# A change to a kernel

A Trainium2 kernel in raw Bass. Each change is traced through the code before it is run; then its result is given, and at the end why.

## The inputs

From the reference program:

~~~python
kernel_name = 'mk_xattn_ffn_d1_seqx_r4_8ee709'
~~~

The reference program's inputs, by name, type and shape:

~~~text
x: float32 [1, 2048, 256]
ctx_1024: float32 [1, 1601, 256]
mask_BxS2_ik0: int32 [1, 1601]
L0_xattn_Wq: float32 [256, 256]
L0_xattn_Wk: float32 [256, 256]
L0_xattn_Wv: float32 [256, 256]
L0_xattn_Wo: float32 [256, 256]
L0_xattn_Wg: float32 [256, 256]
L0_xattn_bg: float32 [256]
L0_ffn_gate_w: float32 [256, 8]
L0_ffn_w1: float32 [8, 256, 128]
L0_ffn_w2: float32 [8, 128, 256]
L0_ffn_w3: float32 [8, 256, 128]
~~~

## The kernel

This version passes the check below. Parts that the changes do not touch are left out, as marked.

~~~python
from contextlib import ExitStack
import numpy as np
import concourse.bass as bass
from concourse import mybir
F32 = mybir.dt.float32
BF16 = mybir.dt.bfloat16
F32R = mybir.dt.float32r
I32 = mybir.dt.int32
ALU = mybir.AluOpType
ACT = mybir.ActivationFunctionType
AX_X = mybir.AxisListType.X
P = 128
TOK, KEYS, D, H, DK = 2048, 1601, 256, 16, 16
E, HID = 8, 128
CH = 512
NC = TOK // CH
TPC = CH // P
NT = TOK // P
KT = (KEYS + P - 1) // P
KD = D // P
KP = 1602
G = H // 4
O_BANK = 7
ORDER = (1, 2, 3, 0)
POS = {c: p for p, c in enumerate(ORDER)}
NSLOT = 2
MASKED = -(2.0 ** 99)
FLOOR = -1.0e20
TINY = 1.0e-30
PASS = 1 / 2.4
READ_ACT, READ_DVE, SIGNAL, DRAIN = 50, 65, 30, 170
RELOAD, SWITCH, HOP, LOAD, PIECE = 107, 110, 2500, 9000, 3000
SPREAD = 0.6
AHEAD = 1000
TOLERANCE = 100
MOST = {"st": 3, "mx": 5}
PATIENCE = {"turn": 1000, "route": 3000, "project": 6000, "weights": 0, "feed": 4000}
EPS = 1e-5
VW = DK + 1
Y_BANKS = (5, 6)
Q_PARTS = (0, 0, 1)
HALF = P // 2
K_PARTS = (0, 1, 0)
HP = H // 2
GP = 2
ROW_MASK = len(Q_PARTS) * DK
ROW_MAX = HALF - 2
ROWS = HALF
KEYS_OF = ((0, 1), (2,), (3,), ())
FIRST_M = (1, 0, 0, 0)
FIRST_TILE = (0, 8, 12, KT, KT)
ARRIVE = {"x": 5500, "wk": 6800, "wq": 8000, "wv": 12000, "wg": 18000, "ctx": (6800, 8500, 20000, 22000)}
def key_tiles(c):
    return min(TPC * (c + 1), KT)
def key_rows(j):
    return min(P, KEYS - P * j)
def chunk_keys(c):
    return min(CH, KEYS - CH * c)
def unit_width(n, j):
    return CH - max(0, P * (j - TPC * ORDER[n // G]))
def max_pieces(n):
    c, out = ORDER[n // G], []
    for qt in range(TPC):
        i = TPC * c + qt
        seen = min(P * (i + 1), KEYS)
        spans = [(0, min(seen, CH))]
        if seen > CH:
            pieces = -(-(seen - CH) // CH)
            width = -(-(seen - CH) // (2 * pieces)) * 2
            spans += [(min(CH + width * k, seen - width), width) for k in range(pieces)]
        for slot, (k0, w) in enumerate(spans):
            for h in range(4):
                out.append((qt, h, k0, w, i < KT and k0 + w == seen, slot))
    return out
def mate(e):
    return (*e[:-1], e[-1] + 1)
def early(e):
    return POS[e[3]] == 0 if e[1] == "q" else e[3] in KEYS_OF[0]
def fast(e):
    return early(e) and e[2] == 0
def on_dve(e):
    return e[0] == "norm" and e[1] == 0 and POS[e[2]] == 0
def projections(p):
    c = ORDER[p]
    norm = [("bn", 0, c), ("stat", 0, c), ("norm", 0, c)]
    turn = [("xT0", c, 0), ("xT0", c, 1)]
    gate = [("gate", c, 0), ("gate", c, 1)]
    values = [("v", t) for t in range(FIRST_TILE[p], FIRST_TILE[p + 1])]
    if p == 0:
        select = {(w, k): [("sel", w, k, pair) for pair in range(4)] for w, k in (("k", 0), ("k", 1), ("q", c))}
        return [*norm, ("kq", "k", 0, 0), ("kq", "k", 0, 1), *select["k", 0], *turn, *select["k", 1], ("kq", "q", 0, c),
                ("kq", "k", 1, 0), *select["q", c], ("kq", "k", 1, 1), ("kload", p), ("kq", "q", 1, c), ("qload", p), *values, *gate]
    steps = [*norm]
    for k in KEYS_OF[p]:
        steps += [("kq", "k", 0, k), ("kq", "k", 1, k), ("kload", p)]
    half = len(values) // 2
    return [*steps, *values[:half], *turn, ("kq", "q", 0, c), ("kq", "q", 1, c), ("qload", p), *values[half:], *gate, ("sigmoid", c)]
def router(c):
    return [("gT", c, 0), ("gT", c, 1), ("wo", c, 0), ("wo", c, 1), ("bn", 1, c), ("stat", 1, c),
            ("norm", 1, c), ("xT1", c, 0), ("xT1", c, 1), ("logits", c), ("rexp", c), ("rank0", c), ("rank1", c),
            ("rank", c), ("sT", c)]
# ... lines 102 to 117 left out
def finish(c):
    return [(kind, c, part) for part in range(2) for kind in ("yT", "out")]
def consumer(e):
    kind = e[0]
    if kind == "kq":
        return "dve" if early(e) else "act"
    if kind == "sel":
        return ("act", "dve")[e[3] % 2]
    if kind in ("v", "xT0", "st", "mT", "sT"):
        return "act"
    if kind in ("gT", "xT1"):
        return "act" if POS[e[1]] < NC - 1 else "dve"
    return "dve" if kind in ("gate", "mx", "oT", "wo", "logits", "a", "b", "yT") else None
def pe_time(e):
    kind = e[0]
    if kind == "kq":
        return 8 * PASS * (chunk_keys(e[3]) if e[1] == "k" else CH)
    if kind == "st":
        return PASS * unit_width(e[2], e[3]) + 25
    if kind == "mx":
        return PASS * max_pieces(e[1])[e[2]][3] + 25
    if kind == "pv":
        return 4 * PASS * unit_width(e[2], e[3]) + 60
    return {"sel": 460, "v": 860, "gate": 1720, "wo": 1720, "xT0": 450, "xT1": 450, "gT": 450, "oT": 450, "sT": 450, "mT": 230,
            "logits": 900, "a": 1380, "b": 1380, "y": 1400, "yT": 500}.get(kind, 0)
def read_time(e):
    kind, per = e[0], (1 / 1.2, READ_ACT) if consumer(e) == "act" else (1 / 0.96, READ_DVE)
    if kind == "kq":
        return (2 if consumer(e) == "act" else 1) * (per[0] * (chunk_keys(e[3]) if e[1] == "k" else CH) + per[1])
    if kind == "st":
        return per[0] * unit_width(e[2], e[3]) + per[1]
    if kind == "mx":
        return per[0] * max_pieces(e[1])[e[2]][3] + per[1]
    if kind in ("v", "logits"):
        return per[0] * D + per[1]
    return per[0] * CH + per[1] + (450 if kind == "oT" else 90 if kind in ("a", "b", "wo", "gate", "yT") else 0)
ALONE = {"bn": ("dve", 750), "stat": ("dve", 1350), "mred": ("dve", 170),
# ... lines 155 to 157 left out
THEN = {"stat": 1050, "mred": 1100, "mT": 2300, "xs": 2300, "ws": 2700, "h": 1200, "hl": 1200, "gm": 750, "norm": 2100}
def make_plan():
# ... lines 160 to 163 left out
    values = []
# ... lines 165 to 181 left out
    }
    total = sum(pe_time(("mx", n, k)) for n in range(NC * G) for k in range(pieces[n]))
    share = [sum(pe_time(("mx", n, k)) for n in range(G * p, G * (p + 1)) for k in range(pieces[n])) / total for p in range(NC)]
    due, before = {}, 0.0
    for p in range(2, NC):
        steps = projections(p)
        before += share[p - 2]
        for i, e in enumerate(steps):
            due[e] = before + share[p - 1] * SPREAD * i / len(steps)
    plan, places, done, others = [], {}, {}, {"pool": [(9500.0, -1, ("v_ones",))], "sp": []}
    lane, last, column, seen = [0.0, 0.0], 0.0, False, 0.0
    free = {"act": 0.0, "dve": 0.0, "pool": 0.0}
    bank_free, bank_user = [0.0] * 8, [None] * 8
    loaded, norm, stage_free, kq_count, kq_index = 0.0, None, [0.0, 0.0], 0, {}
    def all_st(n):
        return [("st", last_unit[n], n, key_tiles(ORDER[n // G]) - 1, h) for h in range(4)]
    def needs(e):
        kind = e[0]
        if kind in ("bn", "stat", "norm"):
# ... lines 201 to 249 left out
        if kind in ("logits", "rexp", "rank0", "rank1", "rank", "sT"):
# ... lines 251 to 265 left out
        if kind in ("a", "b"):
# ... lines 267 to 281 left out
    def arrival(e):
        kind = e[0]
        if kind == "bn" and not e[1]:
            return ARRIVE["x"] if POS[e[2]] == 0 else 20000
        if kind == "kq":
            return ARRIVE["ctx"][e[3]] if e[1] == "k" else ARRIVE["wq"]
        return {"v": ARRIVE["wv"], "gate": ARRIVE["wg"]}.get(kind, 0)
    def start(e):
# ... lines 290 to 293 left out
        at = max([done[d] for d in needs(e)], default=0.0)
        at = max(at, arrival(e))
# ... lines 296 to 300 left out
            at = max(at, stage_free[kq_count % 2] - pe_time(e))
        if e[0] in ("st", "mx"):
            at = max(at, lane[half(e)], last + 4)
        else:
            at = max(at, *lane)
        if e[0] in ("st", "mx"):
            at = max(at, *lane)
        if consumer(e):
            at = max(at, sorted(bank_free[b] for b in banks(e))[1 if e[0] in ("st", "mx") else 0] + SIGNAL)
        if e[0] in MOST:
            most = MOST[e[0]] if "maxima" in streams else 6
            held = sorted((bank_free[b] for b in range(7) if bank_user[b] and bank_user[b][0] == e[0]), reverse=True)
            if len(held) >= most - 1:
                at = max(at, held[most - 2] + SIGNAL)
        if column != (e[0] == "pv"):
            at += SWITCH
        return at
    def banks(e):
        return range(5) if feeding else range(7)
    def serve(engine, at, cost):
        free[engine] = max(free[engine], at) + cost
        return free[engine]
    def on_pool(e, at):
        begin = max(free["pool"], at)
        others["pool"].append((begin, len(plan), e))
        return serve("pool", at, THEN[e[0]])
    def on_sp(e, at):
        others["sp"].append((at, len(plan), e))
    def alone(e, at):
        nonlocal loaded
        kind = e[0]
        if kind in ALONE:
# ... lines 333 to 335 left out
        if kind in THEN:
            at = on_pool(e, at) + 60
        elif kind in ("kload", "qload"):
# ... lines 339 to 344 left out
        elif kind in ("prologue_end", "out"):
# ... lines 346 to 351 left out
        kind = e[0]
        if kind == "bn":
            norm = e[1:]
        elif kind in ("xT0", "xT1") and e[2] == 1:
# ... lines 356 to 361 left out
        idle = at > max(last, *lane) + 1
        end = at + pe_time(e) + (RELOAD if idle else 0)
        if kind in ("st", "mx"):
# ... lines 365 to 369 left out
        done[e] = end + DRAIN
        engine = consumer(e)
# ... lines 372 to 407 left out
    def deadline(name, e, at):
        if name == "maxima" and e[1] >= G * (NC - 1):
            return first_at[e] + 5000
        if name in ("scores", "maxima") and consumer(e) and e[0] != "mT":
            return free[consumer(e)] - pe_time(e) - DRAIN - (AHEAD if name == "scores" else 0)
        if name == "values" and e[0] == "pv":
            more = sum(len(g) for g in streams["scores"] if g[0][1] <= e[1] + 1) if "scores" in streams else 0
            return free["act"] + more * 476 - pe_time(e) - 400
        if name == "project" and loads_made < 4:
            return first_at[e] + 500
        return first_at[e] + PATIENCE.get(name, 0)
# ... lines 419 to 436 left out
        _, name, e, at = best
        both = (e, mate(e)) if e[0] in ("st", "mx") else (e,)
        for one in both:
# ... lines 440 to 447 left out
        for one in both:
            put(one, at)
    return plan, units, places, {k: [e for _, _, e in sorted(v)] for k, v in others.items()}
def half(e):
    return (e[4] if e[0] == "st" else max_pieces(e[1])[e[2]][1]) % 2 if e[0] in ("st", "mx") else 0
def build(nc, x, ctx_t, mask, wq_t, wk_t, wv_t, wo_t, wg_t, bg, gate_w, w1, w2, w3, out):
    plan, units, places, others = make_plan()
    item_at = {}
    for engine in ("act", "dve"):
# ... lines 457 to 473 left out
    with ExitStack() as ctx:
        def sb(name, shape, dt, stack=ctx):
            return stack.enter_context(nc.sbuf_tensor(name, shape, dt))
        def sem(name):
            return ctx.enter_context(nc.semaphore(name))
        def scratch(name, shape, dt):
            return nc.dram_tensor(name, shape, dt, kind="Internal").ap()
# ... lines 481 to 488 left out
        vaug = sb("vaug", [P, KT * H * VW + 16], F32)
        kaug0 = sb("kaug0", [P, HP, CH], F32R)
        probs = sb("probs", [P, NSLOT, 4, CH], F32)
# ... lines 492 to 503 left out
        ident = sb("ident", [P, P], F32)
        eye_b = sb("eye_b", [P, 3, P], BF16)
        tri_b = sb("tri_b", [P, 3, P], BF16)
        lower = sb("lower", [P, E, E], F32)
# ... lines 508 to 516 left out
        minus_half = sb("minus_half", [P, TPC], F32)
# ... lines 518 to 546 left out
        h_lo = sb("h_lo", [P, 2, CH], F32R)
        words = probs[:, :, :, :].rearrange("p s h q -> p (s h q)")
        y_sb = words[:, 0:4 * CH].rearrange("p (s a q) -> p s a q", s=2, a=KD)
        idle_rows = qaug[:, 1, :, :].rearrange("p h q -> p (h q)")
        aug_rows = idle_rows[0:ROWS - ROW_MASK, 0:KP]
        ones_all = idle_rows[:, KP:KP + CH]
        sel = idle_rows[:, KP + CH:KP + 2 * CH].rearrange("p (s j) -> p s j", s=4)
        mark = idle_rows[:, KP + 2 * CH:KP + 2 * CH + 2 * P].rearrange("p (s j) -> p s j", s=2)
        mask_i = words[:, 0:KEYS].bitcast(I32)
        scale_bc = qaug[:, 0, :, :].bitcast(F32)
        vflat = vaug[:, 0:KT * H * VW].rearrange("p (t h w) -> p t h w", t=KT, h=H)
        ident_b = eye_b[:, 1, :]
        psum = {i: ctx.enter_context(nc.psum_tensor(f"bank{i}", [P, CH], F32)) for i in range(8)}
        def bank_of(e):
            return psum[places[e][0]]
        def keys_at(b, rows, hp, k0, w):
            side = kaug0[b:b + rows, hp, k0:k0 + w] if k0 < CH else kaug1[b:b + rows, hp, k0 - CH:k0 - CH + w]
            return side
        def made(e):
            return (act_full if consumer(e) == "act" else dve_full), item_at[e] + 1
        def taken(e):
            return (act_read if consumer(e) == "act" else dve_read), item_at[e] + 1
        ld = {k: sem(f"ld_{k}") for k in ("wk", "wq", "wv", "wg", "bg", "wo", "gw", "mask", "w1", "w3", "w2")}
        ld_ctx = [sem(f"ld_ctx{i}") for i in range(NC)]
        ld_x = [sem(f"ld_x{i}") for i in range(NC)]
        consts = sem("consts")
        aug_src = sem("aug_src")
        spot_ready = sem("spot_ready")
        sel_ready = sem("sel_ready")
        aug_k = sem("aug_k")
        aug_q = sem("aug_q")
        v_ones = sem("v_ones")
        pmax_set = sem("pmax_set")
        bias_ready = sem("bias_ready")
        act_full = sem("act_full")
        act_read = sem("act_read")
        dve_full = sem("dve_full")
        dve_read = sem("dve_read")
        hi_ready = sem("hi_ready")
        lo_ready = sem("lo_ready")
        parts_out = [sem(f"parts_out{i}") for i in range(2)]
        k_landed = [sem(f"k_landed{i}") for i in range(NC)]
        q_landed = [sem(f"q_landed{i}") for i in range(NC)]
        var_ready = sem("var_ready")
        rstd_ready = sem("rstd_ready")
# ... lines 592 to 618 left out
        def xn_user(i):
            second, c = next(k for k, at in norm_at.items() if at == i)
            return ("xT1" if second else "xT0", c, 1)
        def sel_dst(e):
            _, what, c, pair = e
            if what == "q":
                return qaug[:, 0, pair, :]
            return kaug0[:, pair, :] if c == 0 else kaug1[:, pair, CH * (c - 1):CH * c]
        def lower_part(engine, e):
            i, (_, what, m, c) = kq_at[e], e
            w = min(CH, KEYS - CH * c) if what == "k" else CH
            parts = stage[i % 2]
            engine.wait_ge(hi_ready, i + 1)
            if consumer(e) == "act":
                engine.wait_ge(*taken(e))
            left = rest[:, 0:w] if consumer(e) == "act" else bank_of(e)[:, 0:w]
            return engine.tensor_tensor(parts[:, 1, 0:w], left, parts[:, 0, 0:w], ALU.subtract)
        def lower_made(e):
            if consumer(e) == "dve":
                return taken(e)
            return lo_ready, sum(1 for other, i in kq_at.items() if consumer(other) == "act" and i <= kq_at[e])
        def parts_left(e):
            i = kq_at[e]
            return parts_out[i % 2], 16 * sum(1 for o, k in kq_at.items() if not fast(o) and k % 2 == i % 2 and k <= i)
        @block.sync
        def _(sp):
            def tiles(w):
                return w.rearrange("(a p) n -> p a n", p=P)
            def keys_in(c):
                k0, k1 = CH * c, min(CH * (c + 1), KEYS)
                sp.dma_start(ctx_sb[:, :, k0:k1], tiles(ctx_t)[:, :, k0:k1]).then_inc(ld_ctx[c], 16)
            def weights_in(name, dst, src):
                sp.dma_start(dst[:, :, :], tiles(src)).then_inc(ld[name], 16)
            def rows_in(c):
                xv = x.rearrange("(t p) d -> p t d", p=P)
                sp.dma_start(x_sb[:, TPC * c:TPC * (c + 1), :], xv[:, TPC * c:TPC * (c + 1), :]).then_inc(ld_x[c], 16)
            weights_in("wk", wk_sb, wk_t)
            keys_in(0)
            keys_in(1)
            sp.wait_ge(ld_ctx[0], 16)
            weights_in("wv", wv_sb, wv_t)
            sp.wait_ge(aug_src, 1)
            sp.wait_ge(bias_ready, 1)
            for half in range(2):
                b, above = HALF * half + ROW_MASK, HALF * (half + 1)
                for dst, k0, w in ((kaug0[b:above, 4:HP, :], 0, CH), (kaug1[b:above, 4:HP, :], CH, KP - CH),
                                   (kaug1[b:above, 0:4, CH:KP - CH], 2 * CH, KP - 2 * CH)):
                    sp.dma_start(dst.bitcast(F32), aug_rows[:, k0:k0 + w].bitcast(F32).unsqueeze(1).to_broadcast([above - b, 4, w])).then_inc(aug_k, 16)
            weights_in("wg", wg_sb, wg_t)
            keys_in(2)
            rows_in(ORDER[1])
            keys_in(3)
# ... lines 671 to 674 left out
            for e in others["sp"]:
                kind = e[0]
                if kind == "kq":
                    i, (_, what, m, c) = kq_at[e], e
                    w = min(CH, KEYS - CH * c) if what == "k" else CH
                    parts = k_parts if what == "k" else q_parts
                    sp.wait_ge(hi_ready, i + 1)
                    sp.wait_ge(*lower_made(e))
                    sp.dma_start(parts[:, P * m:P * (m + 1), CH * c:CH * c + w].rearrange("a p q -> p a q"),
                                 stage[i % 2][:, :, 0:w].bitcast(F32)).then_inc(parts_out[i % 2], 16)
                elif kind in ("kload", "qload"):
                    p, what = e[1], kind[0]
                    chunks = KEYS_OF[p] if what == "k" else (ORDER[p],)
                    for c in chunks:
                        for m in range(FIRST_M[p], 2):
                            sp.wait_ge(*parts_left(("kq", what, m, c)))
                    if what == "q" and p == 1:
                        sp.wait_ge(aug_k, 96)
                        sp.wait_ge(aug_q, 32)
                        sp.wait_ge(*made(last_sel))
                    if what == "q" and p < 2:
                        sp.wait_ge(*taken(("sel", "q", ORDER[0], 0)))
                        heads = 4 if p == 0 else HP
                        for half in range(2):
# ... lines 699 to 705 left out
                    for r in range(len(Q_PARTS)):
                        for half in range(2):
                            b = HALF * half + DK * r
                            for c in chunks:
# ... lines 710 to 717 left out
                                sp.dma_start(dst.bitcast(F32), src.rearrange("(h b d) q -> b d h q", b=2, d=DK)[half][:, hp0:HP]
                                             ).then_inc((k_landed if what == "k" else q_landed)[p], 16)
                elif kind == "prologue_end":
                    for engine in ("act", "dve"):
                        sp.wait_ge(*taken(early_of[engine]))
                    for s in range(2):
                        sp.wait_ge(*parts_left([o for o in kq_list if not fast(o) and kq_at[o] % 2 == s][-1]))
                    for part, name, src in ((0, "w1", w1), (1, "w3", w3)):
                        dst = w_sb[:, :, part, :].rearrange("p e (a h) -> p e a h", a=KD)
                        for a in range(KD):
                            sp.dma_start(dst[:, :, a, :], src[:, P * a:P * (a + 1), :].rearrange("e p h -> p e h")
                                         ).then_inc(ld[name], 16)
                    sp.dma_start(w_sb[:, :, 2, :], w2.rearrange("e h d -> h e d")).then_inc(ld["w2"], 16)
                elif kind == "sT":
                    c = e[1]
# ... lines 733 to 744 left out
                elif kind == "out":
                    _, c, part = e
                    t0 = TPC * c + 2 * part
                    sp.wait_ge(*taken(("yT", c, part)))
                    sp.dma_start(out.rearrange("(t p) d -> p t d", p=P)[:, t0:t0 + 2, :], x_sb[:, t0:t0 + 2, :]).then_inc(out_done, 16)
            sp.wait_ge(out_done, 32 * NC)
        @block.gpsimd
        def _(pool):
            def select(dst, src, pattern, base, mult, op, fill):
                return pool.affine_select(out=dst, in_=src, compare_op=op, fill=fill, base=base,
                                          pattern=pattern, channel_multiplier=mult)
            pool.memset(aug_rows.bitcast(F32), 1.0).then_inc(aug_src, 1)
            pool.memset(ones_all.bitcast(F32), 1.0).then_inc(aug_src, 1)
            pool.memset(ident[:, :], 0.0).then_inc(consts, 1)
            pool.memset(minus_half[:, :], -0.5).then_inc(consts, 1)
            pool.memset(sel[:, :, :].bitcast(F32), 0.0).then_inc(sel_ready, 1)
            pool.memset(mark[:, :, :].bitcast(F32), 0.0).then_inc(sel_ready, 1)
            pool.wait_ge(consts, 2)
            select(ident[:, :], ident[:, :], [[-1, P]], 0, 1, ALU.not_equal, 1.0).then_inc(consts, 1)
            marks = mark[:, :, :].bitcast(F32).rearrange("p a (b r) -> p a b r", b=2)
            pool.wait_ge(sel_ready, 2)
            pool.memset(marks[:, 0, :, ROW_MASK:ROW_MASK + 1], 1.0).then_inc(sel_ready, 1)
            pool.memset(marks[:, 1, :, ROW_MASK + 1:ROWS], 1.0).then_inc(sel_ready, 1)
            pool.wait_ge(spot_ready, 1)
            places_of = sel[:, :, :].rearrange("p s (b r d) -> p s b r d", b=2, r=HALF // DK)
            own = spot[:, :].rearrange("p (b d) -> p b d", b=2)
            for s, parts in ((0, K_PARTS), (2, Q_PARTS)):
                for part in range(2):
                    for r in (r for r in range(len(parts)) if parts[r] == part):
                        pool.tensor_copy(places_of[:, s + part, :, r, :], own).then_inc(sel_ready, 1)
            pool.memset(eye_b[:, :, :], 0.0).then_inc(consts, 1)
            pool.memset(tri_b[:, :, :], 0.0).then_inc(consts, 1)
            pool.memset(lower[:, :, :], 1.0).then_inc(consts, 1)
            pool.wait_ge(consts, 6)
            for i in range(3):
                select(eye_b[:, i, :], eye_b[:, i, :], [[-1, P]], HALF * (i - 1), 1, ALU.not_equal, 1.0).then_inc(consts, 1)
                select(tri_b[:, i, :], tri_b[:, i, :], [[-1, P]], HALF * (i - 1), 1, ALU.is_ge, MASKED).then_inc(consts, 1)
            select(lower[:, :, :], lower[:, :, :], [[1, E], [-1, E]], 0, 0, ALU.is_gt, 0.0).then_inc(consts, 1)
            norms = 0
            for e in others["pool"]:
                kind = e[0]
                if kind == "v_ones":
                    pool.memset(vaug[:, :], 1.0).then_inc(v_ones, 1)
                elif kind == "stat":
                    norms += 1
                    pool.wait_ge(var_ready, norms)
                    if norms > 1:
                        pool.wait_ge(xn_ready, norms - 1)
                    pool.tensor_tensor(rstd[:, :], var_e[:, :], minus_half[:, :], ALU.pow).then_inc(rstd_ready, 1)
                elif kind == "norm":
                    _, second, c = e
                    i = norm_at[(second, c)]
                    pool.wait_ge(rstd_ready, i + 1)
                    if i:
                        pool.wait_ge(*made(xn_user(i - 1)))
                    for t in range(TPC):
                        last = pool.tensor_scalar(xn_sb[:, t, :], x_sb[:, TPC * c + t, :], stat2[:, t, 0:1],
                                                  rstd[:, t:t + 1], ALU.subtract, ALU.mult)
                    last.then_inc(xn_ready, 1)
# ... lines 804 to 811 left out
                elif kind == "ws":
                    ex = e[1]
                    if ex == 0:
                        for name, times in (("w1", KD), ("w3", KD), ("w2", 1)):
                            pool.wait_ge(ld[name], 16 * times)
                        pool.wait_ge(*made(last_st[last_unit[keys_done]]))
                        pool.wait_ge(*made(last_mx[keys_done]))
# ... lines 819 to 821 left out
                elif kind == "h":
                    i = feed_at[e[1:]]
                    pool.wait_ge(silu_done, i + 1)
                    pool.wait_ge(*taken(("b", *e[1:])))
                    pool.tensor_tensor(v_sb[:, i % 2, :], u_sb[i % 2][:, :], v_sb[:, i % 2, :], ALU.mult).then_inc(h_ready, 1)
                elif kind == "hl":
                    i = feed_at[e[1:]]
                    pool.wait_ge(h_hi_ready, i + 1)
                    pool.tensor_tensor(h_lo[:, i % 2, :], v_sb[:, i % 2, :], h_hi[:, i % 2, :].bitcast(F32), ALU.subtract).then_inc(h_lo_ready, 1)
                elif kind == "mred":
# ... lines 832 to 835 left out
                    if n >= 2:
                        pool.wait_ge(*taken(("mT", n - 2)))
                    pool.tensor_scalar(nmax[:, s, :], rmax[:, s, :], FLOOR, -1.0, ALU.max, ALU.mult).then_inc(nm_step, 1)
                    pool.wait_ge(nm_step, 2 * n + 1)
                    pool.tensor_copy(nmax_b[:, s, :, :, 0, :], view).then_inc(nm_step, 1)
# ... lines 841 to 851 left out
                elif kind == "gm":
# ... lines 853 to 855 left out
                    view = att_sb[:, :, 64 * g:64 * (g + 1)]
                    pool.wait_ge(*taken(("oT", n)))
                    pool.wait_ge(gate_ready, p + 1)
                    pool.tensor_tensor(view, view,
                                       gate_sb[:, c, :].rearrange("p (t d) -> p t d", t=TPC)[:, :, 64 * g:64 * (g + 1)],
                                       ALU.mult).then_inc(gated, 1)
        @block.scalar
        def _(act):
# ... lines 864 to 866 left out
            for pair in range(4):
                act.dma_start(mask_i[32 * pair:32 * pair + 1, :], mask).then_inc(ld["mask"], 16)
            act.dma_start(wq_sb[:, :, :], wq_t.rearrange("(a p) n -> p a n", p=P)).then_inc(ld["wq"], 16)
            act.dma_start(bg_sb[:, :], bg.partition_broadcast(P)).then_inc(ld["bg"], 16)
            for e in plan:
# ... lines 872 to 919 left out
                elif kind == "sigmoid":
                    for c in ORDER[0:2] if POS[e[1]] == 1 else (e[1],):
                        act.wait_ge(*taken(("gate", c, 1)))
                        act.activation(gate_sb[:, c, :], gate_sb[:, c, :], ACT.Sigmoid).then_inc(gate_ready, 1)
                elif kind == "ocopy":
                    n = e[1]
                    act.wait_ge(pv_done, last_unit[n] + 1)
                    if n >= 1:
                        act.wait_ge(*made(("oT", n - 1)))
                    act.activation(o_sb[:, :], psum[O_BANK][:, :], ACT.Copy).then_inc(o_copied, 1)
                elif kind == "st":
                    _, u, n, j, h = e
# ... lines 932 to 957 left out
                elif kind == "xs":
                    c = e[1]
                    act.wait_ge(*taken(("xT1", c, 1)))
                    if POS[c] == 0:
                        act.wait_ge(*made(last_st[last_unit[keys_done]]))
# ... lines 963 to 972 left out
                elif kind == "ycopy":
# ... lines 974 to 978 left out
                    for a in range(KD):
                        act.activation(y_sb[:, POS[c] % 2, a, :], psum[Y_BANKS[a]][:, :], ACT.Copy).then_inc(y_copied, 1)
                elif kind == "hl":
                    _, c, ex = e
# ... lines 983 to 986 left out
                    act.activation(h_hi[:, i % 2, :], v_sb[:, i % 2, :], ACT.Copy).then_inc(h_hi_ready, 1)
        @block.vector
        def _(dve):
            steps = [0]
            def step(ins):
                ins.then_inc(dve_step, 1)
                steps[0] += 1
                dve.wait_ge(dve_step, steps[0])
            dve.memset(pmax[:, :, :, :, :], MASKED).then_inc(pmax_set, 1)
            dve.wait_ge(pmax_set, 1)
            dve.wait_ge(ld["mask"], 64)
            dve.wait_ge(aug_src, 2)
            for pair in range(4):
                row, w = 32 * pair, 2 * CH if pair else KEYS
                dve.tensor_scalar(idle_rows[row:row + 1, 0:w], mask_i[row:row + 1, 0:w], 0, MASKED,
                                  ALU.is_equal, ALU.mult).then_inc(bias_ready, 1)
            dve.wait_ge(consts, 3)
            dve.tensor_reduce(spot[:, :], ident[:, :].rearrange("p (a j) -> p j a", a=4), AX_X, ALU.add).then_inc(spot_ready, 1)
            norms = 0
            for e in plan:
                kind = e[0]
                if consumer(e) == "dve":
                    dve.wait_ge(*made(e))
                    bank = bank_of(e)
                if kind == "kq" and consumer(e) == "dve":
                    lower_part(dve, e).then_inc(dve_read, 1)
                elif kind == "sel" and consumer(e) == "dve":
                    dve.tensor_copy(sel_dst(e), bank[:, :]).then_inc(dve_read, 1)
                elif kind == "bn":
# ... lines 1016 to 1018 left out
                    else:
                        dve.wait_ge(*taken(("wo", c, 1)))
                    for t in (0, 1):
                        last = dve.bn_stats(stat6[:, t, :], x_sb[:, TPC * c + t, :])
# ... lines 1023 to 1032 left out
                    step(last)
                    dve.tensor_scalar(var_e[:, :], stat2[:, :, 1], EPS, None, ALU.add).then_inc(var_ready, 1)
                elif kind == "norm" and on_dve(e):
                    c = e[2]
                    dve.wait_ge(rstd_ready, 1)
                    for t in range(TPC):
                        last = dve.tensor_scalar(xn_sb[:, t, :], x_sb[:, TPC * c + t, :], stat2[:, t, 0:1],
                                                 rstd[:, t:t + 1], ALU.subtract, ALU.mult)
                    last.then_inc(xn_ready, 1)
                elif kind == "xT1" and consumer(e) == "dve":
                    _, c, half = e
                    dve.wait_ge(gated, G * (POS[c] + 1))
                    dst = gate_sb[:, c, :].rearrange("p (a t q) -> p t a q", a=KD, q=P)[:, 2 * half:2 * half + 2, :, :]
                    dve.tensor_copy(dst, bank[:, :].rearrange("p (t a q) -> p t a q", t=2, a=KD)).then_inc(dve_read, 1)
                elif kind == "gT" and consumer(e) == "dve":
                    _, c, half = e
                    dve.wait_ge(*made(("wo", ORDER[POS[c] - 1], 1)))
                    dst = att_t[:, :, :].rearrange("p a (t q) -> p t a q", q=P)[:, 2 * half:2 * half + 2, :, :]
                    dve.tensor_copy(dst, bank[:, :].rearrange("p (t a q) -> p t a q", t=2, a=KD)).then_inc(dve_read, 1)
                elif kind == "gate":
                    _, c, half = e
                    if (POS[c], half) == (0, 0):
                        dve.wait_ge(ld["bg"], 16)
                    dve.tensor_tensor(gate_sb[:, c, CH * half:CH * (half + 1)].rearrange("p (t d) -> p t d", t=2),
                                      bank[:, :].rearrange("p (t d) -> p t d", t=2),
                                      bg_sb[:, :].unsqueeze(1).to_broadcast([P, 2, D]), ALU.add).then_inc(dve_read, 1)
                elif kind == "mx":
                    _, n, k = e
                    qt, h, k0, w, _, slot = max_pieces(n)[k]
                    dve.tensor_reduce(pmax[:, n % 2, qt, h, slot:slot + 1], bank[:, 0:w], AX_X,
                                      ALU.max).then_inc(dve_read, 1)
                elif kind == "mred":
                    n = e[1]
# ... lines 1066 to 1068 left out
                    dve.tensor_reduce(rmax[:, n % 2, :], pmax[:, n % 2, :, :, :].rearrange("p t h k -> p (t h) k"), AX_X,
                                      ALU.max).then_inc(mx_reduced, 1)
                elif kind == "oT":
                    n = e[1]
# ... lines 1073 to 1076 left out
                    if g == 0 and p:
                        dve.wait_ge(*made(("gT", ORDER[p - 1], 1)))
                    dve.tensor_tensor(att_sb[:, :, 64 * g:64 * (g + 1)].rearrange("p t (h d) -> p t h d", h=4),
                                      view[:, :, :, 0:DK], rinv[:, :, :].unsqueeze(3).to_broadcast([P, TPC, 4, DK]),
                                      ALU.mult).then_inc(dve_read, 1)
                elif kind == "wo":
                    _, c, half = e
# ... lines 1084 to 1103 left out
                elif kind == "rank1":
                    c = e[1]
                    dve.wait_ge(*made(("wo", c, 1)))
                    four = [P, TPC, E, E]
                    other = r_prob[:, :, :].unsqueeze(2).to_broadcast(four)
                    own = r_prob[:, :, :].unsqueeze(3).to_broadcast(four)
                    dve.tensor_tensor(r_gt[:, :, :, :], other, own, ALU.is_gt).then_inc(dve_step, 1)
                    dve.tensor_tensor(r_eq[:, :, :, :], other, own, ALU.is_equal).then_inc(dve_step, 1)
                    steps[0] += 2
                    dve.wait_ge(dve_step, steps[0])
                elif kind == "rank":
                    c = e[1]
                    four = [P, TPC, E, E]
                    dve.wait_ge(consts, 13)
                    step(dve.tensor_tensor(r_eq[:, :, :, :], r_eq[:, :, :, :],
                                           lower[:, :, :].unsqueeze(1).to_broadcast(four), ALU.mult))
                    step(dve.tensor_tensor(r_gt[:, :, :, :], r_gt[:, :, :, :], r_eq[:, :, :, :], ALU.add))
                    step(dve.tensor_reduce(r_rank[:, :, :], r_gt[:, :, :, :], AX_X, ALU.add))
                    if POS[c]:
                        dve.wait_ge(*made(("sT", ORDER[POS[c] - 1])))
                    dve.scalar_tensor_tensor(out=scale_sb[:, :, :], in0=r_rank[:, :, :], scalar=1.5,
                                             in1=r_prob[:, :, :], op0=ALU.is_lt, op1=ALU.mult).then_inc(scale_ready, 1)
                elif kind == "a":
                    _, c, ex = e
                    i = feed_at[(c, ex)]
                    dve.wait_ge(s_landed[ex], 16 * (POS[c] + 1))
                    if i >= 2:
                        dve.wait_ge(h_ready, i - 1)
                    dve.tensor_tensor(u_sb[i % 2][:, :], bank[:, :], scale_bc[:, ex, :], ALU.mult).then_inc(dve_read, 1)
                elif kind == "b":
                    _, c, ex = e
                    i = feed_at[(c, ex)]
                    if i >= 2:
                        dve.wait_ge(h_lo_ready, i - 1)
                    dve.tensor_tensor(v_sb[:, i % 2, :], bank[:, :], scale_bc[:, ex, :], ALU.mult).then_inc(dve_read, 1)
                elif kind == "yT":
                    _, c, part = e
# ... lines 1141 to 1144 left out
        def _(pe):
            def make(e):
                was = places[e][1]
                if was:
                    pe.wait_ge(*taken(was))
                return bank_of(e)
            def contract(dst, lhs, rhs):
                for a in range(KD):
                    last = pe.matmul(dst, lhs(a), rhs(a), start=(a == 0), stop=(a == KD - 1))
                return last
            for e in plan:
                kind = e[0]
                if kind == "kq":
                    _, what, m, c = e
                    w = min(CH, KEYS - CH * c) if what == "k" else CH
                    if what == "k":
                        if c == 0:
                            pe.wait_ge(ld["wk"], 16)
                        pe.wait_ge(ld_ctx[c], 16)
                        wt, moving = wk_sb, ctx_sb[:, :, CH * c:CH * c + w]
                    else:
                        if POS[c] == 0:
                            pe.wait_ge(ld["wq"], 16)
                        pe.wait_ge(*taken(("xT0", c, 1)))
                        wt, moving = wq_sb, xn_t[:, :, :]
                    bank = make(e)
                    contract(bank[:, 0:w], lambda a: wt[:, a, P * m:P * (m + 1)],
                             lambda a: moving[:, a, :]).then_inc(made(e)[0], 1)
                elif kind == "sel":
                    _, what, c, pair = e
                    of = ("kq", what, 0, c)
                    i = kq_at[of]
                    if e == first_sel:
                        pe.wait_ge(sel_ready, 4 + len(K_PARTS) + len(Q_PARTS))
                        pe.wait_ge(bias_ready, 4)
                        pe.wait_ge(aug_src, 2)
                    if pair == 0:
                        pe.wait_ge(hi_ready, i + 1)
                        pe.wait_ge(*lower_made(of))
                    bank, rows, s = make(e)[:, :], slice(32 * pair, 32 * pair + 32), 0 if what == "k" else 2
                    for part in range(2):
                        pe.matmul(bank, sel[rows, s + part, :], stage[i % 2][rows, part, :], start=(part == 0), stop=False)
                    one = slice(32 * pair, 32 * pair + 1)
                    if what == "k":
                        pe.matmul(bank, mark[one, 0, :], idle_rows[one, CH * c:CH * (c + 1)], start=False, stop=False)
                    pe.matmul(bank, mark[one, 1 if what == "k" else 0, :], ones_all[one, :], start=False, stop=True).then_inc(made(e)[0], 1)
                elif kind == "v":
                    t = e[1]
                    r = key_rows(t)
                    if t == 0:
                        pe.wait_ge(ld["wv"], 16)
                    bank = make(e)
                    contract(bank[0:r, 0:D], lambda a: ctx_sb[:, a, P * t:P * t + r],
                             lambda a: wv_sb[:, a, :]).then_inc(act_full, 1)
                elif kind in ("xT0", "xT1"):
                    _, c, half = e
                    first = kind == "xT0"
                    if first and POS[c] == 0:
                        pe.wait_ge(consts, 3)
                    pe.wait_ge(xn_ready, norm_at[(0 if first else 1, c)] + 1)
                    bank = make(e)
# ... lines 1206 to 1210 left out
                elif kind == "gate":
                    _, c, half = e
                    if (POS[c], half) == (0, 0):
                        pe.wait_ge(ld["wg"], 16)
                    bank = make(e)
                    for t in range(2):
# ... lines 1217 to 1220 left out
                elif kind == "mx":
# ... lines 1222 to 1227 left out
                    if e == first_mx[n]:
                        if n == 0:
                            pe.wait_ge(consts, 13)
                            for engine in ("act", "dve"):
                                pe.wait_ge(*taken(sel_of[engine]))
# ... lines 1233 to 1250 left out
                    for one in last:
                        one.then_inc(dve_full, 1)
                elif kind == "mT":
                    n = e[1]
# ... lines 1255 to 1383 left out
def kernel(x, ctx_1024, mask_BxS2_ik0, L0_xattn_Wq, L0_xattn_Wk, L0_xattn_Wv, L0_xattn_Wo, L0_xattn_Wg, L0_xattn_bg,
# ... lines 1385 to 1405 left out
    args = [nc.dram_tensor(k, a.shape, mybir.dt.from_np(a.dtype), kind="ExternalInput").ap() for k, a in arrays.items()]
    out = nc.dram_tensor("out", (TOK, D), F32, kind="ExternalOutput").ap()
# ... lines 1408 to 1411 left out
~~~

## The check

Each version is built for the chip and then run in the instruction-level simulator with its race detector on. The run must end, and the outputs must be finite and agree with the reference within bounds. A version can fail by a data race, a semaphore race, a deadlock, NaN or inf, wrong values, a read of memory that it has not written, or a refusal by the build. The simulator fills memory that was never written with NaN and refuses most reads of bytes that still belong to an earlier tile. The race detector takes semaphore waits and drains, with what follows from them, as order. Queue order serves between TensorE's matmuls and transposes, except in the row-tile case below; on another engine it does not order a compute instruction's write after an earlier compute instruction's read, whatever the distance. It also counts as data races, when nothing orders them, two engines on one PSUM bank and 32-partition quadrant, reads included; two matmuls from different row tiles of one tiling mode into one bank and quadrant; and two Pool instructions in which different Q7 cores both read or both write the same 16 partitions, the cores being counted from each operand's start partition. A wait on an engine's compute instruction covers its earlier compute instructions. Most reads of SBUF or PSUM bytes last written under another tensor's name are refused, padding included.

## Change 1, to the kernel above

~~~diff
--- before.py
+++ after.py
@@ -31,6 +31,7 @@
 READ_ACT, READ_DVE, SIGNAL, DRAIN = 50, 65, 30, 170
 RELOAD, SWITCH, HOP, LOAD, PIECE = 107, 110, 2500, 9000, 3000
 SPREAD = 0.6
+IDLE_PRODUCTS = 16
 AHEAD = 1000
 TOLERANCE = 100
 MOST = {"st": 3, "mx": 5}
@@ -88,8 +89,8 @@
     values = [("v", t) for t in range(FIRST_TILE[p], FIRST_TILE[p + 1])]
     if p == 0:
         select = {(w, k): [("sel", w, k, pair) for pair in range(4)] for w, k in (("k", 0), ("k", 1), ("q", c))}
-        return [*norm, ("kq", "k", 0, 0), ("kq", "k", 0, 1), *select["k", 0], *turn, *select["k", 1], ("kq", "q", 0, c),
-                ("kq", "k", 1, 0), *select["q", c], ("kq", "k", 1, 1), ("kload", p), ("kq", "q", 1, c), ("qload", p), *values, *gate]
+        return [*norm, ("kq", "k", 0, 0), *turn, ("kq", "k", 0, 1), *select["k", 0], ("kq", "q", 0, c), *select["k", 1],
+                *select["q", c], ("kq", "k", 1, 0), ("kq", "k", 1, 1), ("kload", p), ("kq", "q", 1, c), ("qload", p), *values, *gate]
     steps = [*norm]
     for k in KEYS_OF[p]:
         steps += [("kq", "k", 0, k), ("kq", "k", 1, k), ("kload", p)]
@@ -138,7 +139,7 @@
         return PASS * max_pieces(e[1])[e[2]][3] + 25
     if kind == "pv":
         return 4 * PASS * unit_width(e[2], e[3]) + 60
-    return {"sel": 460, "v": 860, "gate": 1720, "wo": 1720, "xT0": 450, "xT1": 450, "gT": 450, "oT": 450, "sT": 450, "mT": 230,
+    return {"sel": 230, "v": 860, "gate": 1720, "wo": 1720, "xT0": 450, "xT1": 450, "gT": 450, "oT": 450, "sT": 450, "mT": 230,
             "logits": 900, "a": 1380, "b": 1380, "y": 1400, "yT": 500}.get(kind, 0)
 def read_time(e):
     kind, per = e[0], (1 / 1.2, READ_ACT) if consumer(e) == "act" else (1 / 0.96, READ_DVE)
@@ -188,7 +189,7 @@
         before += share[p - 2]
         for i, e in enumerate(steps):
             due[e] = before + share[p - 1] * SPREAD * i / len(steps)
-    plan, places, done, others = [], {}, {}, {"pool": [(9500.0, -1, ("v_ones",))], "sp": []}
+    plan, places, done, others = [], {}, {}, {"pool": [], "sp": []}
     lane, last, column, seen = [0.0, 0.0], 0.0, False, 0.0
     free = {"act": 0.0, "dve": 0.0, "pool": 0.0}
     bank_free, bank_user = [0.0] * 8, [None] * 8
@@ -307,6 +308,8 @@
             at = max(at, *lane)
         if consumer(e):
             at = max(at, sorted(bank_free[b] for b in banks(e))[1 if e[0] in ("st", "mx") else 0] + SIGNAL)
+        if e[0] == "sel" and not e[3]:
+            at = max(at, sorted(bank_free[b] for b in banks(e))[3] + SIGNAL)
         if e[0] in MOST:
             most = MOST[e[0]] if "maxima" in streams else 6
             held = sorted((bank_free[b] for b in range(7) if bank_user[b] and bank_user[b][0] == e[0]), reverse=True)
@@ -553,6 +556,7 @@
         sel = idle_rows[:, KP + CH:KP + 2 * CH].rearrange("p (s j) -> p s j", s=4)
         mark = idle_rows[:, KP + 2 * CH:KP + 2 * CH + 2 * P].rearrange("p (s j) -> p s j", s=2)
         mask_i = words[:, 0:KEYS].bitcast(I32)
+        idle = probs[:, 1, 0, :]
         scale_bc = qaug[:, 0, :, :].bitcast(F32)
         vflat = vaug[:, 0:KT * H * VW].rearrange("p (t h w) -> p t h w", t=KT, h=H)
         ident_b = eye_b[:, 1, :]
@@ -578,6 +582,8 @@
         v_ones = sem("v_ones")
         pmax_set = sem("pmax_set")
         bias_ready = sem("bias_ready")
+        row_ready = sem("row_ready")
+        idle_set = sem("idle_set")
         act_full = sem("act_full")
         act_read = sem("act_read")
         dve_full = sem("dve_full")
@@ -658,7 +664,7 @@
             sp.wait_ge(ld_ctx[0], 16)
             weights_in("wv", wv_sb, wv_t)
             sp.wait_ge(aug_src, 1)
-            sp.wait_ge(bias_ready, 1)
+            sp.wait_ge(row_ready, 1)
             for half in range(2):
                 b, above = HALF * half + ROW_MASK, HALF * (half + 1)
                 for dst, k0, w in ((kaug0[b:above, 4:HP, :], 0, CH), (kaug1[b:above, 4:HP, :], CH, KP - CH),
@@ -753,14 +759,14 @@
             def select(dst, src, pattern, base, mult, op, fill):
                 return pool.affine_select(out=dst, in_=src, compare_op=op, fill=fill, base=base,
                                           pattern=pattern, channel_multiplier=mult)
+            pool.memset(ident[:, :], 0.0).then_inc(consts, 1)
+            pool.memset(minus_half[:, :], -0.5).then_inc(consts, 1)
+            pool.wait_ge(consts, 2)
+            select(ident[:, :], ident[:, :], [[-1, P]], 0, 1, ALU.not_equal, 1.0).then_inc(consts, 1)
             pool.memset(aug_rows.bitcast(F32), 1.0).then_inc(aug_src, 1)
             pool.memset(ones_all.bitcast(F32), 1.0).then_inc(aug_src, 1)
-            pool.memset(ident[:, :], 0.0).then_inc(consts, 1)
-            pool.memset(minus_half[:, :], -0.5).then_inc(consts, 1)
             pool.memset(sel[:, :, :].bitcast(F32), 0.0).then_inc(sel_ready, 1)
             pool.memset(mark[:, :, :].bitcast(F32), 0.0).then_inc(sel_ready, 1)
-            pool.wait_ge(consts, 2)
-            select(ident[:, :], ident[:, :], [[-1, P]], 0, 1, ALU.not_equal, 1.0).then_inc(consts, 1)
             marks = mark[:, :, :].bitcast(F32).rearrange("p a (b r) -> p a b r", b=2)
             pool.wait_ge(sel_ready, 2)
             pool.memset(marks[:, 0, :, ROW_MASK:ROW_MASK + 1], 1.0).then_inc(sel_ready, 1)
@@ -772,25 +778,36 @@
                 for part in range(2):
                     for r in (r for r in range(len(parts)) if parts[r] == part):
                         pool.tensor_copy(places_of[:, s + part, :, r, :], own).then_inc(sel_ready, 1)
-            pool.memset(eye_b[:, :, :], 0.0).then_inc(consts, 1)
-            pool.memset(tri_b[:, :, :], 0.0).then_inc(consts, 1)
-            pool.memset(lower[:, :, :], 1.0).then_inc(consts, 1)
-            pool.wait_ge(consts, 6)
-            for i in range(3):
-                select(eye_b[:, i, :], eye_b[:, i, :], [[-1, P]], HALF * (i - 1), 1, ALU.not_equal, 1.0).then_inc(consts, 1)
-                select(tri_b[:, i, :], tri_b[:, i, :], [[-1, P]], HALF * (i - 1), 1, ALU.is_ge, MASKED).then_inc(consts, 1)
-            select(lower[:, :, :], lower[:, :, :], [[1, E], [-1, E]], 0, 0, ALU.is_gt, 0.0).then_inc(consts, 1)
+            def later_constants():
+                pool.wait_ge(ld["mask"], 64)
+                for pair in (1, 2, 3):
+                    row = 32 * pair
+                    if pair == 1:
+                        pool.wait_ge(rstd_ready, 1)
+                    else:
+                        pool.wait_ge(bias_ready, pair - 1)
+                    pool.tensor_scalar(idle_rows[row:row + 1, 0:2 * CH], mask_i[row:row + 1, 0:2 * CH], 0, MASKED,
+                                       ALU.is_equal, ALU.mult).then_inc(bias_ready, 1)
+                pool.wait_ge(bias_ready, 3)
+                pool.memset(eye_b[:, :, :], 0.0).then_inc(consts, 1)
+                pool.memset(tri_b[:, :, :], 0.0).then_inc(consts, 1)
+                pool.memset(lower[:, :, :], 1.0).then_inc(consts, 1)
+                pool.wait_ge(consts, 6)
+                for i in range(3):
+                    select(eye_b[:, i, :], eye_b[:, i, :], [[-1, P]], HALF * (i - 1), 1, ALU.not_equal, 1.0).then_inc(consts, 1)
+                    select(tri_b[:, i, :], tri_b[:, i, :], [[-1, P]], HALF * (i - 1), 1, ALU.is_ge, MASKED).then_inc(consts, 1)
+                select(lower[:, :, :], lower[:, :, :], [[1, E], [-1, E]], 0, 0, ALU.is_gt, 0.0).then_inc(consts, 1)
             norms = 0
             for e in others["pool"]:
                 kind = e[0]
-                if kind == "v_ones":
-                    pool.memset(vaug[:, :], 1.0).then_inc(v_ones, 1)
-                elif kind == "stat":
+                if kind == "stat":
                     norms += 1
                     pool.wait_ge(var_ready, norms)
                     if norms > 1:
                         pool.wait_ge(xn_ready, norms - 1)
                     pool.tensor_tensor(rstd[:, :], var_e[:, :], minus_half[:, :], ALU.pow).then_inc(rstd_ready, 1)
+                    if norms == 1:
+                        later_constants()
                 elif kind == "norm":
                     _, second, c = e
                     i = norm_at[(second, c)]
@@ -993,15 +1010,11 @@
                 steps[0] += 1
                 dve.wait_ge(dve_step, steps[0])
             dve.memset(pmax[:, :, :, :, :], MASKED).then_inc(pmax_set, 1)
+            dve.memset(idle[:, :], 1.0).then_inc(idle_set, 1)
             dve.wait_ge(pmax_set, 1)
-            dve.wait_ge(ld["mask"], 64)
-            dve.wait_ge(aug_src, 2)
-            for pair in range(4):
-                row, w = 32 * pair, 2 * CH if pair else KEYS
-                dve.tensor_scalar(idle_rows[row:row + 1, 0:w], mask_i[row:row + 1, 0:w], 0, MASKED,
-                                  ALU.is_equal, ALU.mult).then_inc(bias_ready, 1)
             dve.wait_ge(consts, 3)
             dve.tensor_reduce(spot[:, :], ident[:, :].rearrange("p (a j) -> p j a", a=4), AX_X, ALU.add).then_inc(spot_ready, 1)
+            dve.memset(vaug[:, :], 1.0).then_inc(v_ones, 1)
             norms = 0
             for e in plan:
                 kind = e[0]
@@ -1039,6 +1052,9 @@
                         last = dve.tensor_scalar(xn_sb[:, t, :], x_sb[:, TPC * c + t, :], stat2[:, t, 0:1],
                                                  rstd[:, t:t + 1], ALU.subtract, ALU.mult)
                     last.then_inc(xn_ready, 1)
+                    dve.wait_ge(ld["mask"], 64)
+                    dve.wait_ge(aug_src, 1)
+                    dve.tensor_scalar(idle_rows[0:1, 0:KEYS], mask_i[0:1, :], 0, MASKED, ALU.is_equal, ALU.mult).then_inc(row_ready, 1)
                 elif kind == "xT1" and consumer(e) == "dve":
                     _, c, half = e
                     dve.wait_ge(gated, G * (POS[c] + 1))
@@ -1152,6 +1168,10 @@
                 for a in range(KD):
                     last = pe.matmul(dst, lhs(a), rhs(a), start=(a == 0), stop=(a == KD - 1))
                 return last
+            ones = idle.bitcast(BF16)
+            pe.wait_ge(idle_set, 1)
+            for _ in range(IDLE_PRODUCTS):
+                pe.matmul(psum[O_BANK][:, :], ones[:, 0:P], ones[:, 0:CH], start=True, stop=True)
             for e in plan:
                 kind = e[0]
                 if kind == "kq":
@@ -1176,18 +1196,27 @@
                     i = kq_at[of]
                     if e == first_sel:
                         pe.wait_ge(sel_ready, 4 + len(K_PARTS) + len(Q_PARTS))
-                        pe.wait_ge(bias_ready, 4)
+                        pe.wait_ge(row_ready, 1)
+                        pe.wait_ge(bias_ready, 3)
                         pe.wait_ge(aug_src, 2)
-                    if pair == 0:
-                        pe.wait_ge(hi_ready, i + 1)
-                        pe.wait_ge(*lower_made(of))
-                    bank, rows, s = make(e)[:, :], slice(32 * pair, 32 * pair + 32), 0 if what == "k" else 2
+                    if pair:
+                        continue
+                    pe.wait_ge(hi_ready, i + 1)
+                    pe.wait_ge(*lower_made(of))
+                    four = [("sel", what, c, k) for k in range(4)]
+                    bank = [make(o)[:, :] for o in four]
                     for part in range(2):
-                        pe.matmul(bank, sel[rows, s + part, :], stage[i % 2][rows, part, :], start=(part == 0), stop=False)
-                    one = slice(32 * pair, 32 * pair + 1)
+                        for k in range(4):
+                            rows = slice(32 * k, 32 * k + 32)
+                            pe.matmul(bank[k], sel[rows, (0 if what == "k" else 2) + part, :], stage[i % 2][rows, part, :],
+                                      start=(part == 0), stop=False)
                     if what == "k":
-                        pe.matmul(bank, mark[one, 0, :], idle_rows[one, CH * c:CH * (c + 1)], start=False, stop=False)
-                    pe.matmul(bank, mark[one, 1 if what == "k" else 0, :], ones_all[one, :], start=False, stop=True).then_inc(made(e)[0], 1)
+                        for k in range(4):
+                            one = slice(32 * k, 32 * k + 1)
+                            pe.matmul(bank[k], mark[one, 0, :], idle_rows[one, CH * c:CH * (c + 1)], start=False, stop=False)
+                    for k in range(4):
+                        one = slice(32 * k, 32 * k + 1)
+                        pe.matmul(bank[k], mark[one, 1 if what == "k" else 0, :], ones_all[one, :], start=False, stop=True).then_inc(made(four[k])[0], 1)
                 elif kind == "v":
                     t = e[1]
                     r = key_rows(t)
~~~

### Trace

1. The hunks in order.
- `IDLE_PRODUCTS = 16`: a new constant.
- `projections(0)`: `*turn` moves ahead of the second key product; `sel` k1 and `sel` q move ahead of `("kq","k",1,0)`.
- `pe_time`: `sel` becomes 230 (planner only).
- `others["pool"]` loses `v_ones`.
- `start`: `sel` pair 0 waits for the fourth free bank.
- New view `idle = probs[:, 1, 0, :]`.
- New semaphores `row_ready` and `idle_set`.
- SP waits on `row_ready` in place of `bias_ready`.
- Pool: `ident` is built first; mask rows 32, 64, 96 and the late constants move into `later_constants()`, run after the first `stat`.
- DVE: memsets `idle` and `vaug`; writes mask row 0 after the first norm.
- PE: 16 products into bank 7; the four `sel` pairs are issued together at pair 0.

2. The `idle` bytes. `words` flattens probs as (s h q), so slot 1 head 0 is columns 2048..2559. `mask_i` is columns 0..1600 and `y_sb` is 0..2047, so neither the mask DMA nor `y_sb` overlaps `idle`. `dve.memset(idle[:, :], 1.0)` fills 512 fp32 words; PE does `pe.wait_ge(idle_set, 1)`. Viewed as BF16 there are 1024 values per partition, the halves of 0x3f800000: 0.0 and 1.0, both finite. The read stays within columns 0..511, under the same tensor. Stationary [P,128] and moving [P,512] are legal, and the output is one bank of fp32.

3. Who overwrites `idle`? ACT's later probabilities. They follow a score product, which PE issues after the idle products, and a wait on that product covers the earlier ones. Closed by the `made` wait on the score entries. That ACT loop is left out, but its source is PE's score bank in either version.

4. Does bank 7 suffer? `banks(e)` is `range(5)` or `range(7)`, so planned items do not take bank 7; `O_BANK` belongs to pv and `ocopy`. The idle products leave written-bits set in all quadrants. The pv code is left out, but bank 7 is reused for each `n` of the passing kernel, each starting with bits set by the one before, so pv must already start its own groups. ACT's first read waits on `pv_done`, after the idle products.

5. Mask row 0. DVE writes `idle_rows[0:1, 0:KEYS]` after `wait_ge(ld["mask"], 64)` and `wait_ge(aug_src, 1)`. Pool's `aug_rows` memset is the first `aug_src` increment and covers partitions 0..15, columns 0..1601. `ones_all` starts at column 1602, so the second increment is not needed for row 0. SP waits `aug_src` 1 and `row_ready` 1, so its DMAs read the finished row with 1.0 at column 1601. PE waits `row_ready` 1 and `aug_src` 2.

6. Mask rows 32, 64, 96. Pool writes columns 0..1023 of each, as DVE did. PE reads `idle_rows[one, CH*c:CH*(c+1)]` for c = 0 and 1 only, so up to column 1023. The increments of `bias_ready` are 1, 2, 3, and PE waits 3. The input is int32 in SBUF and the output is `idle_rows`; Pool already writes an F32R tensor (`h_lo`) and already runs a two-op `tensor_scalar` (`nmax`), so neither the memory nor the form is new to it.

7. Could these one-row Pool operations conflict between Q7 cores? Counted from start partition 32, core 0 touches partitions 32..47, which core 2 serves in the preceding full-width `pow`. For pair 1 the code has `pool.wait_ge(rstd_ready, 1)`, which is that `pow`'s increment and covers earlier Pool work. Pairs 2 and 3 wait `bias_ready` 1 and 2. Before `memset(eye_b)` there is `pool.wait_ge(bias_ready, 3)`. The Trainium skill's GPSIMD page says consecutive Pool instructions are no barrier between cores; each boundary here has a semaphore.

8. Counts on `consts`. ident 1, minus_half 2, `select` 3; three memsets make 6, then seven selects make 13. The waits are 2, 3, 6 and 13. Can the fourth increment come before DVE's wait for 3? Pool reaches it only after `spot_ready`, which DVE raises after that wait. `sel_ready` keeps 2 + 2 + 6 = 10, PE's constant.

9. Is there a cycle between DVE and Pool? DVE: pmax, idle, wait `consts` 3, spot, vaug, then bn and stat. Pool: ident, memsets, wait `spot_ready`, copies, wait `var_ready`, pow, later constants. DVE norm waits `rstd_ready` 1, issued before `later_constants()`, then writes row 0 without needing Pool beyond `aug_src`. PE's first `sel` waits on both, and neither depends on PE. No cycle.

10. SP now blocks on `row_ready`, hence on the first rows of x (chunk 1). The printed SP code loads `rows_in(ORDER[1])` after the wait; the load of chunk `ORDER[0]` is not printed. `ARRIVE["x"]` is 5500, earlier than any weight or key arrival, which fits a load at the left-out start of the ACT block (864 to 866) rather than SP's 671 to 674. This is read off a planner constant, so some doubt remains.

11. `vaug`. DVE memsets all 3552 columns and increments `v_ones` once, the same count as before. DVE has no other printed use of it. The removed Pool branch leaves `if kind == "stat"` heading the chain, and no `v_ones` entry is queued.

12. Stage order. New kq order: k00 (0), k01 (1), q0 (2), k10 (3), k11 (4), q1 (5), identical to the old numbering. q0 reuses stage 0 after `sel` k0, k10 reuses stage 1 after `sel` k1, k11 reuses stage 0 after `sel` q. Each `sel` group precedes its reuser in the list. ACT's own wait is left out; any pair's final increment now comes after all eight reads of `stage`, since those form the first loop.

13. The grouped `sel`. Must the four banks differ? If pair 3 were placed on pair 0's bank, `make` would wait for a read that cannot come. `start` forces `sorted(bank_free...)[3] + SIGNAL`, so four banks are free when pair 0 starts. Pair 0's bank is planned busy for 230 + 170 + 477 = 877 at least, while pair 3 starts near 690; pair 0's bank is thus not free. `put`'s choice is left out, but a free bank remains for each pair.

14. Accumulation and collisions. Row tile k writes only `bank[k]`, and its one-row `mark` products at 32k use the same row tile. `start=(part == 0)` clears only its own bank. PE waits `taken(was)` for all four first. ACT reads bank 0 after the last product there, while PE continues on other banks. The Trainium skill's PSUM page warns about different row tiles in one bank; distinct banks avoid that.

15. Increment order. Pairs 0 and 2 raise `act_full`, 1 and 3 raise `dve_full`, in list order, matching `item_at` when the four sit together as `select[...]` lists them. `last_sel` is still a q select; the final product issued is pair 3's, so `made(last_sel)` still covers reads of `idle_rows` before qload overwrites qaug slot 1. `turn` ahead of k01 needs only `consts` 3 and `xn_ready`, both independent of PE.

16. mask reuse. ACT's overwrite of probs slot 0 follows score products, which come after PE's waits for `row_ready` and `bias_ready` 3. Both mask readers are therefore done.

17. Weighing: no printed line breaks. The riskiest new access is the interleaved `sel` writes to four banks, closed by the fourth-bank term in `start` and the four `make` calls. The leftover doubts are the unseen bank choice and the unseen first x load, either of which would mean a deadlock. The forecast is a pass.

Verdict before the run: it passes the check (chance of passing: 84 in 100).

### Result

The version passed the check. It also gave the right result on a Trainium2 chip.

## Why change 1 passed

A near version failed with a data race:

~~~text
RaceCondition: Serialization hazard (Pool instruction with Q7 core 2 reading SBUF partitions 32-47 then Pool instruction with Q7 core 0 reading SBUF partitions 32-47): the earlier instruction is Pool instruction #21 and engine Pool is only synchronized with Pool instructions through #12 when the current instruction issues; two Q7 cores both reading, or both writing, the same 16 SBUF partitions at the same time can corrupt data and hang the Pool engine (seen on trn2 hardware). Make the Pool engine wait for the earlier instruction's completion before it issues the current one.
Earlier instruction:
[cut]
~~~

From that version to this one:

~~~diff
--- before.py
+++ after.py
@@ -783,6 +783,11 @@
                 for pair in (1, 2, 3):
                     row = 32 * pair
+                    if pair == 1:
+                        pool.wait_ge(rstd_ready, 1)
+                    else:
+                        pool.wait_ge(bias_ready, pair - 1)
                     pool.tensor_scalar(idle_rows[row:row + 1, 0:2 * CH], mask_i[row:row + 1, 0:2 * CH], 0, MASKED,
                                        ALU.is_equal, ALU.mult).then_inc(bias_ready, 1)
+                pool.wait_ge(bias_ready, 3)
                 pool.memset(eye_b[:, :, :], 0.0).then_inc(consts, 1)
                 pool.memset(tri_b[:, :, :], 0.0).then_inc(consts, 1)
~~~

The place most easily broken is `later_constants()` on Pool. Each `tensor_scalar` there works on one row starting at partition 32, 64 or 96. With Q7 cores counted from the operand's start partition, core 0 then touches 32-47, 64-79 or 96-111, partitions that cores 2, 4 and 6 serve in a full-height Pool instruction starting at 0.

The neighbours are full-height: before the rows, `pool.tensor_tensor(rstd[:, :], var_e[:, :], minus_half[:, :], ALU.pow)`; after them, `pool.memset(eye_b[:, :, :], 0.0)`. The waits on `rstd_ready`, on `bias_ready` at `pair - 1`, and on `bias_ready` 3 make Pool see each of these complete before the next issues.

The near version lacks those waits. Its message names core 2 reading 32-47, then core 0 reading 32-47, with Pool instruction #21 not waited for. The pair is likely the `pow` and the row-32 `tensor_scalar`; the cut message does not print it.

The deciding rule comes from the message: two Q7 cores reading, or both writing, the same 16 partitions need a completion wait. The Trainium skill's GPSIMD page agrees that consecutive Pool instructions are no barrier between cores. Before the change DVE wrote these rows, so Pool had no such pair there.

The trace in hindsight. The forecast was right. Step 7 decided it: it takes cores from the start partition, names the `pow` as the earlier neighbour, and finds a wait at each boundary, which is where the near version broke.

One part of step 1 is false: `sel` k1 already stood ahead of `("kq","k",1,0)` in the old list, and what moves is that it now follows `("kq","q",0,c)`. Step 12 works from the right order, so nothing rests on the slip. 

Step 10 read the first x load off a planner constant, and step 13 rested on the left-out `put`; steps 3 and 4 leaned on unprinted ACT and pv code. The pass settles for this build that the run does not deadlock, so the first x rows reach DVE and the four `sel` banks can all be had. Whether other plans would also give four banks was not run.

To carry over. When one-row work at a start partition other than 0 moves onto Pool, check that a completion wait separates it from full-height Pool instructions on both sides, and from its like where their cores could share 16 partitions.
